# A change to a kernel

A Trainium2 kernel in Tile for eight cores. Each change is traced through the code before it is run; then its result is given, and at the end why.

## The inputs

From the reference program:

~~~python
kernel_name = 'mk_conv_seq_d2_conv_nchw512_r4_034d18'
~~~

The reference program's inputs, by name, type and shape, before any split over the cores:

~~~text
x: bfloat16 [32, 128, 32, 32]
L0_conv_W_theta: bfloat16 [64, 128]
L0_conv_b_theta: bfloat16 [64]
L0_conv_W_phi: bfloat16 [64, 128]
L0_conv_b_phi: bfloat16 [64]
L0_conv_W_fuse: bfloat16 [128, 128]
L0_conv_b_fuse: bfloat16 [128]
L1_conv_gn_w: bfloat16 [128]
L1_conv_gn_b: bfloat16 [128]
L1_conv_q_w: bfloat16 [128, 128]
L1_conv_q_b: bfloat16 [128]
L1_conv_k_w: bfloat16 [128, 128]
L1_conv_k_b: bfloat16 [128]
L1_conv_v_w: bfloat16 [128, 128]
L1_conv_v_b: bfloat16 [128]
L1_conv_p_w: bfloat16 [128, 128]
L1_conv_p_b: bfloat16 [128]
~~~

## The kernel

This version passes the check below.

~~~python
import numpy as np
import concourse.bass as bass
import concourse.tile as tile
from concourse import mybir
from concourse.libnrt import get_dma_mask_from_physical
from concourse.replica_groups import logical_to_physical_core_id
BF = mybir.dt.bfloat16
F32 = mybir.dt.float32
ALU = mybir.AluOpType
ACTF = mybir.ActivationFunctionType
ET = mybir.EngineType
N_CORES = 8
NIMG = 4
C = 128
HW = 1024
NK = HW // 128
EPS = 1e-5
GROUPS = [(0, 3), (3, 3), (6, 2)]
NHALF = 3
LAST_GROUPS = [(0, 2), (2, 2), (4, 1), (5, 1), (6, 1), (7, 1)]
ASIDE = [(0, 1, 2)] * 5 + [(0, 1), (), ()]
CHUNKS = {3: 2, 2: 4, 1: 8}
def steps_of(groups):
    return [(g, k, CHUNKS[n]) for g, (_, n) in enumerate(groups) for k in range(0, NK, CHUNKS[n])]
SUM_LO, SUM_HI = 2.0 ** -80, 2.0 ** 80
def input_shard_spec():
    return {"x": (("core_a", "core_b", "hbm"), None, None, None)}
def kernel(tc: tile.TileContext, ins: dict, outs: list) -> None:
    nc = tc.nc
    x = ins["x"]
    out = outs[0]
    xv = x.rearrange("n c h w -> n c (h w)")
    ov = out.rearrange("n c h w -> c n (h w)")
    with (
        tc.tile_pool(name="const", bufs=1) as cp,
        tc.tile_pool(name="xp", bufs=1) as xp,
        tc.tile_pool(name="work", bufs=2) as wp,
        tc.tile_pool(name="pp", bufs=4) as pp,
        tc.tile_pool(name="small", bufs=4) as sp,
        tc.tile_pool(name="turn", bufs=4) as tp,
        tc.psum_pool(name="ps_s", bufs=2) as ps_s,
        tc.psum_pool(name="ps_o", bufs=2) as ps_o,
        tc.psum_pool(name="ps_m", bufs=2) as ps_m,
    ):
        xs = [xp.tile([C, HW], BF, name=f"x{i}") for i in range(NIMG)]
        def ld(eng, name, shape, src):
            t = cp.tile(shape, BF, name=name)
            eng.dma_start(out=t[:], in_=src)
            return t
        col = lambda ap: ap.rearrange("(p o) -> p o", o=1)
        w_th = ld(nc.sync, "w_th", [64, C], ins["L0_conv_W_theta"][:, :])
        w_ph = ld(nc.sync, "w_ph", [64, C], ins["L0_conv_W_phi"][:, :])
        nc.sync.dma_start(out=xs[0][:, 0:512], in_=xv[0][:, 0:512])
        w_fu = ld(nc.sync, "w_fu", [C, C], ins["L0_conv_W_fuse"][:, :])
        nc.sync.dma_start(out=xs[0][:, 512:HW], in_=xv[0][:, 512:HW])
        warm = cp.tile([C, 512], BF, name="warm")
        nc.vector.memset(warm[:], 0.0)
        ident = cp.tile([C, C], BF, name="ident")
        nc.vector.memset(ident[:], 1.0)
        nc.gpsimd.affine_select(out=ident[:], in_=ident[:], compare_op=ALU.is_equal, fill=0.0,
                                base=0, pattern=[[-1, C]], channel_multiplier=1)
        b_th = ld(nc.gpsimd, "b_th", [64, 1], col(ins["L0_conv_b_theta"]))
        b_fu = ld(nc.gpsimd, "b_fu", [C, 1], col(ins["L0_conv_b_fuse"]))
        nc.sync.dma_start(out=xs[1][:], in_=xv[1])
        w_q = ld(nc.sync, "w_q", [C, C], ins["L1_conv_q_w"][:, :])
        w_k = ld(nc.sync, "w_k", [C, C], ins["L1_conv_k_w"][:, :])
        w_v = ld(nc.sync, "w_v", [C, C], ins["L1_conv_v_w"][:, :])
        w_p = ld(nc.gpsimd, "w_p", [C, C], ins["L1_conv_p_w"][:, :])
        gn_w = ld(nc.gpsimd, "gn_w", [C, 1], col(ins["L1_conv_gn_w"]))
        gn_b = ld(nc.gpsimd, "gn_b", [C, 1], col(ins["L1_conv_gn_b"]))
        q_b = ld(nc.gpsimd, "q_b", [C, 1], col(ins["L1_conv_q_b"]))
        v_b = ld(nc.gpsimd, "v_b", [C, 1], col(ins["L1_conv_v_b"]))
        p_b = ld(nc.gpsimd, "p_b", [C, 1], col(ins["L1_conv_p_b"]))
        for i in range(2, NIMG):
            nc.sync.dma_start(out=xs[i][:], in_=xv[i])
        gmat = cp.tile([C, C // 4, 4], F32, name="gmat")
        nc.vector.memset(gmat[:], 0.25)
        nc.gpsimd.affine_select(out=gmat[:], in_=gmat[:], compare_op=ALU.is_ge, fill=0.0,
                                base=0, pattern=[[-4, C // 4], [0, 4]], channel_multiplier=1)
        nc.gpsimd.affine_select(out=gmat[:], in_=gmat[:], compare_op=ALU.is_ge, fill=0.0,
                                base=3, pattern=[[4, C // 4], [0, 4]], channel_multiplier=-1)
        gmatb = cp.tile([C, C], BF, name="gmatb")
        vts = []
        for i in range(3):
            vt = cp.tile([C, NK, C + 1], BF, name=f"vt{i}")
            nc.vector.memset(vt[:, :, C:C + 1], 1.0)
            vts.append(vt)
        ones = cp.tile([C, 1], BF, name="ones")
        nc.vector.memset(ones[:], 1.0)
        mhalf = cp.tile([C, 1], F32, name="mhalf")
        nc.vector.memset(mhalf[:], -0.5)
        gnw_f = cp.tile([C, 1], F32, name="gnw_f")
        gnb_f = cp.tile([C, 1], F32, name="gnb_f")
        bfu_f = cp.tile([C, 1], F32, name="bfu_f")
        def mm(o, l, r, start=True, stop=True, **k):
            return nc.tensor.matmul(o, l, r, start=start, stop=stop, **k)
        def misc(shape, dt=F32):
            return ps_m.tile(shape, dt, name="misc")
        wps = ps_o.tile([C, 512], F32, name="o")
        def busy(n):
            for _ in range(n):
                mm(wps[:, 0:256], warm[:, 0:C], warm[:, 0:256])
        def combined(wl, wr, nm):
            ps = misc([C, C])
            mm(ps[:], wl[:], wr[:])
            t = cp.tile([C, C], BF, name=nm)
            nc.vector.tensor_copy(out=t[:], in_=ps[:])
            return t
        def combined_bias(w, b, nm, add=None):
            ps = misc([C, 1])
            mm(ps[:], w[:], b[:])
            t = cp.tile([C, 1], F32, name=nm)
            if add is None:
                nc.vector.tensor_copy(out=t[:], in_=ps[:])
            else:
                nc.vector.tensor_tensor(out=t[:], in0=ps[:], in1=add[:], op=ALU.add)
            return t
        def transposed(w, nm):
            ps = misc([C, C], BF)
            nc.tensor.transpose(ps[:], w[:], ident[:])
            t = cp.tile([C, C], BF, name=nm)
            nc.vector.tensor_copy(out=t[:], in_=ps[:])
            return t
        L0 = {}
        L1 = {}
        def l1_weights():
            nc.gpsimd.tensor_copy(out=gmatb[:], in_=gmat[:].rearrange("p a b -> p (a b)"))
            for d, b in ((bfu_f, b_fu), (gnw_f, gn_w), (gnb_f, gn_b)):
                nc.gpsimd.tensor_copy(out=d[:], in_=b[:])
            L1.update(at=combined(w_q, w_k, "at1"), scale=float(C) ** -0.5)
            yield
            L1.update(ab=combined_bias(w_k, q_b, "ab1"))
            wpT = transposed(w_p, "wpT")
            yield
            L1.update(wv=combined(w_v, wpT, "wv1"), bo=combined_bias(wpT, v_b, "bo1", add=p_b))
            yield
        vcnt = [0]
        recips = cp.tile([C, 2 * NIMG, NK], F32, name="recips")
        class Unit:
            def __init__(self, L, layer, i):
                self.L, self.layer, self.i = L, layer, i
                self.groups = LAST_GROUPS if layer == 1 and i == NIMG - 1 else GROUPS
                self.steps = steps_of(self.groups)
                self.vt = vts[vcnt[0] % 3]
                self.n = vcnt[0]
                self.aside = ASIDE[self.n]
                vcnt[0] += 1
                self.P, self.O, self.T = {}, {}, {}
            def begin(self, src, resid, res):
                self.src, self.resid, self.res = src, resid, res
                if self.layer == 0:
                    self.st = sp.tile([C, len(self.groups), 6], F32, name="st")
                self.y = wp.tile([C, HW], BF, name="y", bufs=2)
                self.on = wp.tile([C, NK, C], BF, name="on", bufs=2)
            def queries(self, g):
                q0, n = GROUPS[g]
                v = self.src[:, q0 * 128:(q0 + n) * 128]
                if g in self.aside:
                    return v.rearrange("p (a q i) -> p q a i", a=4, q=n)
                return v.rearrange("p (q a i) -> p q a i", a=4, q=n)
            def prep_y(self, g):
                q0, n = GROUPS[g]
                sl = slice(q0 * 128, (q0 + n) * 128)
                ps = misc([C, n * 128])
                mm(ps[:], self.L["at"][:], self.queries(g))
                nc.vector.tensor_scalar(out=self.y[:, sl], in0=ps[:],
                                        scalar1=self.L["ab"][:, 0:1], scalar2=None, op0=ALU.add)
            def prep_v(self, h):
                ps = misc([C, 4, C])
                for j in range(4):
                    k = 4 * h + j
                    mm(ps[:, j, :], self.src[:, k * 128:(k + 1) * 128], self.L["wv"][:])
                nc.vector.tensor_copy(out=self.vt[:, 4 * h:4 * h + 4, 0:C], in_=ps[:])
            def first_y(self):
                w, e = 256, GROUPS[0][1] * 128
                s0, s1 = (ps_s.tile([C, 2, 512], F32, name="s") for _ in range(2))
                v = self.queries(0)
                mm(s0[:, 0, 0:w], self.L["at"][:], v[:, 0:2])
                mm(s1[:, 0, 0:e - w], self.L["at"][:], v[:, 2:3])
                nc.scalar.activation(self.y[:, 0:w], s0[:, 0, 0:w], ACTF.Identity, bias=self.L["ab"][:, 0:1])
                nc.vector.tensor_scalar(out=self.y[:, w:e], in0=s1[:, 0, 0:e - w],
                                        scalar1=self.L["ab"][:, 0:1], scalar2=None, op0=ALU.add)
            def first_v(self, h):
                ps = misc([C, 2, C])
                for j in range(2):
                    k = 2 * h + j
                    mm(ps[:, j, :], self.src[:, k * 128:(k + 1) * 128], self.L["wv"][:])
                nc.vector.tensor_copy(out=self.vt[:, 2 * h:2 * h + 2, 0:C], in_=ps[:])
            def first_scores(self):
                w = GROUPS[0][1] * 128
                p = pp.tile([C, 2, w], BF, name="p")
                for k in range(2):
                    s = ps_s.tile([C, 2, 512], F32, name="s")[:, 0, 0:w] if k else ps_o.tile([C, w], F32, name="o")[:]
                    mm(s, self.src[:, k * 128:(k + 1) * 128], self.y[:, 0:w])
                    nc.scalar.activation(p[:, k], s, ACTF.Exp, scale=self.L["scale"])
                    self.first_v(k)
                self.P[0] = p
            def scores(self, st):
                g, k0, kn = self.steps[st]
                q0, n = self.groups[g]
                w = n * 128
                s = ps_s.tile([C, 2, 512], F32, name="s")
                for j in range(kn):
                    k = k0 + j
                    o = s[:, j // (kn // 2), (j % (kn // 2)) * w:(j % (kn // 2) + 1) * w]
                    mm(o, self.src[:, k * 128:(k + 1) * 128], self.y[:, q0 * 128:q0 * 128 + w])
                p = pp.tile([C, kn, w], BF, name="p")
                sv = s[:, :, 0:w] if kn == 2 else s[:].rearrange("p a (b w) -> p (a b) w", w=w)
                nc.scalar.activation(p[:], sv, ACTF.Exp, scale=self.L["scale"])
                self.P[st] = p
            def av(self, st, within=None):
                g, k0, kn = self.steps[st]
                q0, n = self.groups[g]
                if k0 == 0:
                    self.O[g] = ps_o.tile([C, n, C + 1], F32, name="o")
                p, o = self.P.pop(st), self.O[g]
                for j in range(kn):
                    k = k0 + j
                    for q in range(n):
                        mm(o[:, q, :], p[:, j, q * 128:(q + 1) * 128], self.vt[:, k, :],
                           start=(k == 0 and q == 0), stop=(k == NK - 1), skip_group_check=True)
                    if within and j == kn * 3 // 4 - 1:
                        within()
                if k0 + kn == NK:
                    self.norm(g)
            def last(self, st, late):
                g, k0, kn = self.steps[st]
                p = self.P.pop(st)
                s = ps_s.tile([C, 2, 512], F32, name="s")
                self.O[g] = o = s[:, 0:1, 0:C + 1]
                for k in range(kn):
                    mm(o[:, 0, :], p[:, k, :], self.vt[:, k, :], start=(k == 0), stop=(k == kn - 1))
                    if k == 1:
                        late()
                self.norm(g)
            def norm(self, g):
                q0, n = self.groups[g]
                o = self.O.pop(g)
                r = recips[:, self.n, q0:q0 + n]
                nc.vector.reciprocal(out=r, in_=o[:, :, C])
                if self.groups is LAST_GROUPS and g >= len(self.groups) - 2:
                    nc.scalar.activation(self.on[:, q0, :], o[:, 0, 0:C], ACTF.Identity, scale=r)
                    return
                nc.vector.tensor_tensor(
                    out=self.on[:, q0:q0 + n, :], in0=o[:, :, 0:C],
                    in1=r.unsqueeze(2).to_broadcast([C, n, C]), op=ALU.mult)
            def turn(self, g):
                q0, n = self.groups[g]
                w = 32 * n
                t = tp.tile([C, 4, w], BF, name="t")
                nc.vector.transpose(t[:].rearrange("p b (q i) -> p q b i", q=n),
                                    self.on[:, q0:q0 + n, :].rearrange("p q (b j) -> p q b j", b=4))
                scr = nc.dram_tensor(f"turn{self.n}_{g}", [C, 4, w], BF, kind="Internal")
                nc.sync.dma_start(out=scr[:, :, :], in_=t[:])
                self.T[g] = scr
            def back(self, g):
                scr = self.T[g]
                q0, n = self.groups[g]
                w = 32 * n
                d = tp.tile([C, 4, w], BF, name="d")
                for b in range(4):
                    nc.sync.dma_start(out=d[32 * b:32 * b + 32], in_=scr[:, b, :].rearrange("(a j) r -> j a r", a=4))
                rb = tp.tile([C, 4 * w], F32, name="rb")
                nc.gpsimd.tensor_tensor(out=rb[:], in0=self.resid[:, q0 * 128:(q0 + n) * 128],
                                        in1=self.L["bo"][:, 0:1].to_broadcast([C, 4 * w]), op=ALU.add)
                self.T[g] = d, rb
            def add(self, g):
                d, rb = self.T.pop(g)
                nc.gpsimd.tensor_tensor(out=self.res(g), in0=d[:].rearrange("p a r -> p (a r)"), in1=rb[:],
                                        op=ALU.add)
            def stats(self, g):
                nc.vector.bn_stats(out=self.st[:, g, :], in_=self.res(g))
            def post(self, g):
                q0, n = self.groups[g]
                sl = slice(q0 * 128, (q0 + n) * 128)
                t = misc([C, n * 128], BF)
                for q in range(n):
                    nc.tensor.transpose(t[:, q * 128:(q + 1) * 128], self.on[:, q0 + q, :], ident[:])
                nc.vector.scalar_tensor_tensor(
                    out=self.res(g), in0=t[:], scalar=self.L["bo"][:, 0:1], in1=self.resid[:, sl],
                    op0=ALU.add, op1=ALU.add)
                if self.layer == 0:
                    self.stats(g)
        def group_norm(x1, st, split=False):
            mv = sp.tile([C, 3], F32, name="mv")
            nc.vector.bn_aggr(out=mv[:, 0:2], in_=st[:])
            nc.vector.tensor_scalar(out=mv[:, 2:3], in0=mv[:, 0:1], scalar1=-1.0, scalar2=None, op0=ALU.mult)
            nc.vector.scalar_tensor_tensor(out=mv[:, 1:2], in0=mv[:, 0:1], scalar=mv[:, 0:1],
                                           in1=mv[:, 1:2], op0=ALU.mult, op1=ALU.add)
            if split:
                parts = sp.tile([C, 3, 3], BF, name="parts")
                nc.vector.tensor_copy(out=parts[:, 0, :], in_=mv[:])
                yield
                rest = sp.tile([C, 3], F32, name="rest")
                nc.vector.tensor_tensor(out=rest[:], in0=mv[:], in1=parts[:, 0, :], op=ALU.subtract)
                nc.vector.tensor_copy(out=parts[:, 1, :], in_=rest[:])
                yield
                nc.vector.tensor_tensor(out=parts[:, 2, :], in0=rest[:], in1=parts[:, 1, :], op=ALU.subtract)
            yield
            g = sp.tile([C, 3], F32, name="g")
            if split:
                ps = misc([C, 3, 3])
                mm(ps[:], gmatb[:], parts[:])
                yield
                nc.vector.tensor_reduce(out=g[:], in_=ps[:].rearrange("p s c -> p c s"), op=ALU.add,
                                        axis=mybir.AxisListType.X)
            else:
                ps = misc([C, 3])
                mm(ps[:], gmat[:].rearrange("p a b -> p (a b)"), mv[:])
                yield
                nc.vector.tensor_copy(out=g[:], in_=ps[:])
            var = sp.tile([C, 1], F32, name="var")
            nc.vector.scalar_tensor_tensor(out=var[:], in0=g[:, 0:1], scalar=g[:, 2:3],
                                           in1=g[:, 1:2], op0=ALU.mult, op1=ALU.add)
            rs = sp.tile([C, 1], F32, name="rs")
            nc.vector.tensor_scalar(out=var[:], in0=var[:], scalar1=0.0, scalar2=EPS, op0=ALU.max, op1=ALU.add)
            nc.gpsimd.tensor_tensor(out=rs[:], in0=var[:], in1=mhalf[:], op=ALU.pow)
            yield
            a = sp.tile([C, 1], F32, name="a")
            nc.vector.tensor_tensor(out=a[:], in0=rs[:], in1=gnw_f[:], op=ALU.mult)
            nb = sp.tile([C, 1], F32, name="nb")
            nc.vector.scalar_tensor_tensor(out=nb[:], in0=g[:, 0:1], scalar=a[:, 0:1],
                                           in1=gnb_f[:], op0=ALU.mult, op1=ALU.subtract)
            h = wp.tile([C, HW], BF, name="h")
            nc.vector.tensor_scalar(out=h[:], in0=x1[:], scalar1=a[:, 0:1], scalar2=nb[:, 0:1],
                                    op0=ALU.mult, op1=ALU.subtract)
            yield h
        x1s = [xp.tile([C, HW], BF, name=f"x1_{i}") for i in range(NIMG)]
        PIECES = [(i, q0 * 128, n * 128) for i in range(NIMG - 1) for q0, n in GROUPS]
        PIECES += [(NIMG - 1, q0 * 128, 256) for q0 in range(0, NK, 2)]
        HALVED = range(len(PIECES) - NHALF, len(PIECES))
        gather = [xp.tile([C, N_CORES, w], BF, name=f"ga{j}") for j, (_, _, w) in enumerate(PIECES)]
        flag = cp.tile([1, 1], F32, name="flag")
        flags = cp.tile([1, N_CORES, 1], F32, name="flags")
        def check_sums():
            f = sp.tile([C, 2 * NIMG * NK], F32, name="f")
            ok = sp.tile([C, 2 * NIMG * NK], BF, name="ok")
            rv = recips[:].rearrange("p u q -> p (u q)")
            nc.vector.tensor_scalar(out=f[:], in0=rv, scalar1=1.0 / SUM_HI, scalar2=None, op0=ALU.is_ge)
            nc.vector.scalar_tensor_tensor(out=ok[:], in0=rv, scalar=1.0 / SUM_LO, in1=f[:],
                                           op0=ALU.is_le, op1=ALU.mult)
            return ok
        def count(ok):
            ps = misc([1, 2 * NIMG * NK])
            mm(ps[:], ones[:], ok[:])
            nc.vector.tensor_reduce(out=flag[:], in_=ps[:], op=ALU.min, axis=mybir.AxisListType.X)
        with tc.manual_schedule(engines={ET.PE, ET.DVE, ET.Activation, ET.Pool, ET.SP}), \
             tc.collective(replica_groups=[list(range(N_CORES))],
                           shared_outs=[g[:] for g in gather] + [flags[:]], sems=len(PIECES) + NHALF + 2) as cc:
            FAR = {p: len(PIECES) + j for j, p in enumerate(HALVED)}
            LOCAL, FLAG = len(PIECES) + NHALF, len(PIECES) + NHALF + 1
            LATE = len(PIECES) - 2
            def part(t):
                return lambda g: t[:, GROUPS[g][0] * 128:(GROUPS[g][0] + GROUPS[g][1]) * 128]
            def own(u):
                def at(g):
                    q0, n = u.groups[g]
                    for piece, (pi, c0, w) in enumerate(PIECES):
                        if pi == u.i and c0 <= q0 * 128 < c0 + w:
                            return gather[piece][:, 0, q0 * 128 - c0:(q0 + n) * 128 - c0]
                return at
            def send(piece):
                now = len(GROUPS) <= piece < LATE
                for arm in tc.SwitchCoreId([ET.Pool, ET.SP] if now else [ET.Pool]):
                    rank, base, dst, masks = routes(arm)
                    if rank == 0:
                        cc.wait_entry_barrier(synchronizes=[gather[piece][:, 1:8, :]])
                        if now:
                            store(piece, masks)
                    else:
                        far = rank >= 4 and piece in FAR
                        cc.remote_dma(gather[piece][:, rank, :], gather[piece][:, 0, :],
                                      remote_sem=cc.sems[FAR[piece] if far else piece],
                                      pid=dst % 8, routing_id=arm.pa.rid,
                                      dma_engine_mask=masks[rank], local_sem=cc.sems[LOCAL])
            def routes(arm):
                rank = arm.logical % 8
                base = arm.logical - rank
                node = arm.pa.node_id
                dst = logical_to_physical_core_id(base, node)
                masks = {r: get_dma_mask_from_physical(logical_to_physical_core_id(base + r, node), dst)
                         for r in range(1, 8)}
                return rank, base, dst, masks
            def store(piece, masks):
                i, c0, w = PIECES[piece]
                halves = [(piece, 0, 4), (FAR[piece], 4, 8)] if piece in FAR else [(piece, 0, 8)]
                for sem, r0, r1 in halves:
                    first = max(r0, 1)
                    total = sum(masks[r].bit_count() for r in range(first, r1))
                    cc.wait_inc(cc.sems[sem], total, acquire=[gather[piece][:, first:r1, :]])
                    nc.sync.dma_start(out=ov.rearrange("c (r i) f -> c r i f", r=8)[:, r0:r1, i, c0:c0 + w],
                                      in_=gather[piece][:, r0:r1, :])
            def stores(piece):
                for arm in tc.SwitchCoreId([ET.Pool, ET.SP]):
                    rank, base, dst, masks = routes(arm)
                    if rank == 0:
                        store(piece, masks)
            def finish():
                for arm in tc.SwitchCoreId([ET.Pool, ET.SP]):
                    rank, base, dst, masks = routes(arm)
                    if rank == 0:
                        for piece in range(LATE, len(PIECES)):
                            store(piece, masks)
                    else:
                        cc.wait_inc(cc.sems[LOCAL], len(PIECES) * masks[rank].bit_count(),
                                    acquire_for_writing=[g[:, 0, :] for g in gather], block_collective=True)
            def deliver(u, g):
                q0, n = u.groups[g]
                for piece, (pi, c0, w) in enumerate(PIECES):
                    if pi == u.i and c0 <= q0 * 128 < c0 + w:
                        if (q0 + n) * 128 == c0 + w:
                            send(piece)
                            return piece
            order = [(0, 0), (0, 1), (0, 2), (1, 0), (0, 3), (1, 1), (1, 2), (1, 3)]
            l0 = {}
            def begin(u, h=None):
                if u.layer == 0:
                    u.begin(xs[u.i], xs[u.i], part(x1s[u.i]))
                    l0[u.i] = u
                else:
                    u.begin(h, x1s[u.i], own(u))
            gns, normed = {}, {}
            def norm(u, k, split=False):
                if k == 0:
                    gns[u.i] = group_norm(x1s[u.i], l0[u.i].st, split)
                h = next(gns[u.i])
                if k == 5:
                    normed[u.i] = h
            def plan(n):
                at, after = ({st: [] for st in range(len(units[n].steps))} for _ in range(2))
                inside = {}
                u = units[n]
                if n == 0:
                    w = l1_weights()
                    for st in (2, 3, 4):
                        at[st].append(lambda: next(w))
                else:
                    at[0].append(lambda: u.prep_v(1))
                    at[2 if n > 0 else 3].append(lambda: u.prep_y(2))
                if n + 1 < len(units):
                    nx = units[n + 1]
                    if nx.layer == 0:
                        at[5].append(lambda: begin(nx))
                    else:
                        if nx.i not in gns:
                            at[0].append(lambda: norm(nx, 0))
                            inside[2] = lambda: norm(nx, 3)
                            after[2].append(lambda: norm(nx, 4))
                        at[4].append(lambda: norm(nx, 5))
                        at[5].append(lambda: begin(nx, normed[nx.i]))
                    early = n + 2 < len(units) and n >= 3 and units[n + 2]
                    if early and early.layer == 1 and early.i < NIMG - 1:
                        at[3].append(lambda: norm(early, 0, True))
                        at[4].append(lambda: norm(early, 1))
                        at[5].append(lambda: norm(early, 2))
                        inside[7] = lambda: norm(early, 3)
                        after[7].append(lambda: norm(early, 4))
                    at[6].append(lambda: nx.prep_y(0))
                    at[7].append(lambda: nx.prep_v(0))
                    at[8].append(lambda: nx.prep_y(1))
                return at, after, inside
            def delivered(u, g, n, st):
                piece = deliver(u, g)
                if piece is not None and piece < len(GROUPS):
                    turned.append((due(4, (7, 9, 15)[piece]), lambda n2, st2: stores(piece)))
                    turned.sort(key=lambda e: e[0])
            units = [Unit(L0 if layer == 0 else L1, layer, i) for layer, i in order]
            u0 = units[0]
            busy(11)
            wact = sp.tile([C, 1], F32, name="wact")
            nc.scalar.activation(wact[:], warm[:, 0:1], ACTF.Exp)
            L0.update(at=combined(w_th, w_ph, "at0"), bo=bfu_f, scale=0.125)
            busy(1)
            L0.update(ab=combined_bias(w_ph, b_th, "ab0"))
            u0.begin(xs[0], xs[0], part(x1s[0]))
            l0[0] = u0
            u0.first_y()
            L0["wv"] = transposed(w_fu, "wv0")
            busy(2)
            u0.first_scores()
            u0.scores(1)
            u0.prep_y(1)
            u0.av(0)
            u0.scores(2)
            u0.prep_v(1)
            u0.av(1)
            u0.scores(3)
            u0.prep_y(2)
            pend = []
            turned = []
            def due(n, st):
                while n + 1 < len(units) and st >= len(units[n].steps):
                    st -= len(units[n].steps)
                    n += 1
                return n * 16 + min(st, len(units[n].steps) - 1)
            for n, u in enumerate(units):
                nxt = units[n + 1] if n + 1 < len(units) else None
                at, after, inside = plan(n)
                NS = len(u.steps)
                for st in range(2 if n == 0 else 0, NS):
                    if st + 2 < NS:
                        u.scores(st + 2)
                    elif nxt is not None:
                        nxt.scores(st + 2 - NS)
                    for f in at[st]:
                        f()
                    def post():
                        if pend and pend[0][2] <= (n, st):
                            pu, pg, _ = pend.pop(0)
                            pu.post(pg)
                            if pu.layer == 1:
                                delivered(pu, pg, n, st)
                    while turned and turned[0][0] <= n * 16 + st:
                        _, f = turned.pop(0)
                        f(n, st)
                    if nxt is None and st == NS - 1:
                        u.last(st, post)
                        for g in (len(u.groups) - 2, len(u.groups) - 1):
                            u.post(g)
                        deliver(u, g)
                        break
                    if nxt is not None or st < 2:
                        post()
                    for f in after[st]:
                        f()
                    g, k0, kn = u.steps[st]
                    ending = nxt is None and st >= 2 and pend
                    block = ending and u.groups[pend[0][1]][1] == 1
                    u.av(st, within=post if ending and not block else inside.get(st))
                    if block and st + 3 <= NS:
                        post()
                    if k0 + kn == NK and g in u.aside:
                        def added(n2, st2, u=u, g=g):
                            u.add(g)
                            if u.layer == 1:
                                delivered(u, g, n2, st2)
                        lag = 9 if u.layer else 8
                        turned.append((due(n, st + 1), lambda n2, st2, u=u, g=g: u.turn(g)))
                        turned.append((due(n, st + 4), lambda n2, st2, u=u, g=g: u.back(g)))
                        turned.append((due(n, st + lag), added))
                        if u.layer == 0:
                            turned.append((due(n, st + lag + 1), lambda n2, st2, u=u, g=g: u.stats(g)))
                        turned.sort(key=lambda e: e[0])
                    elif k0 + kn == NK:
                        lag = 1 if nxt is None and st + 3 < NS else 2
                        pend.append((u, g, (n, st + lag) if st + lag < NS else (n + 1, st + lag - NS)))
            count(check_sums())
            inc = cc.remote_dma_broadcast_einops(flags[:], flag[:], remote_sem=cc.sems[FLAG],
                                                 repeat="R p c -> S p R c")
            finish()
            cc.wait_inc(cc.sems[FLAG], inc, acquire=[flags[:]])
        low = sp.tile([1, 1], F32, name="low")
        bad = sp.tile([1, 1], mybir.dt.int32, name="bad")
        nc.vector.tensor_reduce(out=low[:], in_=flags[:].rearrange("p r c -> p (r c)"), op=ALU.min,
                                axis=mybir.AxisListType.X)
        nc.vector.tensor_scalar(out=bad[:], in0=low[:], scalar1=float(C) - 0.5, scalar2=None, op0=ALU.is_lt)
        cond = nc.values_load(bad[:], min_val=0, max_val=1)
        def safe_layer(L, src, resid, dst):
            y = wp.tile([C, HW], BF, name="y", bufs=2)
            vt = vts[0]
            for h in range(2):
                sl = slice(h * 512, (h + 1) * 512)
                ps = misc([C, 512])
                mm(ps[:], L["at"][:], src[:, sl])
                nc.vector.tensor_scalar(out=y[:, sl], in0=ps[:], scalar1=L["ab"][:, 0:1], scalar2=None,
                                        op0=ALU.add)
                ps = misc([C, 4, C])
                for j in range(4):
                    k = 4 * h + j
                    mm(ps[:, j, :], src[:, k * 128:(k + 1) * 128], L["wv"][:])
                nc.vector.tensor_copy(out=vt[:, 4 * h:4 * h + 4, 0:C], in_=ps[:])
            with tc.For_i(0, HW, 128) as q:
                sl = bass.ds(q, 128)
                yq = sp.tile([C, C], BF, name="yq")
                nc.vector.tensor_copy(out=yq[:], in_=y[:, sl])
                s = ps_s.tile([C, 2, 512], F32, name="s")
                for h in range(2):
                    mm(s[:, h, :], yq[:], src[:, h * 512:(h + 1) * 512])
                m = sp.tile([C, 1], F32, name="m")
                nc.vector.tensor_reduce(out=m[:], in_=s[:], op=ALU.max, axis=mybir.AxisListType.XY)
                nc.vector.tensor_scalar(out=m[:], in0=m[:], scalar1=-L["scale"], scalar2=None, op0=ALU.mult)
                p = pp.tile([C, HW], BF, name="p")
                nc.scalar.activation(p[:], s[:].rearrange("p a b -> p (a b)"), ACTF.Exp,
                                     bias=m[:, 0:1], scale=L["scale"])
                t = misc([C, HW], BF)
                for k in range(NK):
                    nc.tensor.transpose(t[:, k * 128:(k + 1) * 128], p[:, k * 128:(k + 1) * 128], ident[:])
                pt = pp.tile([C, HW], BF, name="p")
                nc.vector.tensor_copy(out=pt[:], in_=t[:])
                o = ps_o.tile([C, C + 1], F32, name="o")
                for k in range(NK):
                    mm(o[:], pt[:, k * 128:(k + 1) * 128], vt[:, k, :], start=(k == 0), stop=(k == NK - 1))
                r = sp.tile([C, 1], F32, name="r")
                nc.vector.reciprocal(out=r[:], in_=o[:, C:C + 1])
                on = sp.tile([C, C], BF, name="on1")
                nc.vector.tensor_scalar(out=on[:], in0=o[:, 0:C], scalar1=r[:, 0:1], scalar2=None, op0=ALU.mult)
                t = misc([C, C], BF)
                nc.tensor.transpose(t[:], on[:], ident[:])
                nc.vector.scalar_tensor_tensor(out=dst[:, sl], in0=t[:], scalar=L["bo"][:, 0:1],
                                               in1=resid[:, sl], op0=ALU.add, op1=ALU.add)
        with tc.If(cond != 0, preferred_fallthrough_block=False):
            res = pp.tile([C, NIMG, HW], BF, name="sres", bufs=1)
            xt = pp.tile([C, HW], BF, name="sx", bufs=1)
            x1t = pp.tile([C, HW], BF, name="sx1", bufs=1)
            x2t = pp.tile([C, HW], BF, name="sx2", bufs=1)
            with tc.For_i(0, NIMG, 1) as i:
                nc.sync.dma_start(out=xt[:], in_=x[bass.ds(i, 1)].rearrange("n c h w -> (n c) (h w)"))
                safe_layer(L0, xt, xt, x1t)
                st = sp.tile([C, 2, 6], F32, name="st2")
                for h in range(2):
                    nc.vector.bn_stats(out=st[:, h, :], in_=x1t[:, h * 512:(h + 1) * 512])
                safe_layer(L1, list(group_norm(x1t, st))[-1], x1t, x2t)
                nc.vector.tensor_copy(out=res[:, bass.ds(i, 1), :], in_=x2t[:].unsqueeze(1))
            ga = wp.tile([C, N_CORES, NIMG * HW], BF, name="safe", bufs=1)
            with tc.collective(replica_groups=[list(range(N_CORES))], shared_outs=[ga[:]], sems=1) as cc:
                inc = cc.remote_dma_broadcast_einops(ga[:], res[:].rearrange("p i f -> p (i f)"),
                                                     remote_sem=cc.sems[0], repeat="R p f -> S p R f")
                cc.wait_inc(cc.sems[0], inc, acquire=[ga[:]])
                nc.sync.dma_start(out=ov, in_=ga[:].rearrange("p r (i f) -> p (r i) f", i=NIMG))
~~~

## The check

Each version is built for the chip and then run in the instruction-level simulator with its race detector on. The run must end, and the outputs must be finite and agree with the reference within bounds. A version can fail by a data race, a semaphore race, a deadlock, NaN or inf, wrong values, a read of memory that it has not written, or a refusal by the build. The simulator fills memory that was never written with NaN and refuses most reads of bytes that still belong to an earlier tile. Tile gives a tile its slot at its first write; tiles of one tag take their slots in the order in which the code first writes them, while other ready work may be reordered; a deadlock over slots is found when the kernel is built. The race detector takes semaphore waits and drains, with what follows from them, as order. Queue order serves between TensorE's matmuls and transposes, except in the row-tile case below; on another engine it does not order a compute instruction's write after an earlier compute instruction's read, whatever the distance. It also counts as data races, when nothing orders them, two engines on one PSUM bank and 32-partition quadrant, reads included; two matmuls from different row tiles of one tiling mode into one bank and quadrant; and two Pool instructions in which different Q7 cores both read or both write the same 16 partitions, the cores being counted from each operand's start partition. A wait on an engine's compute instruction covers its earlier compute instructions. Most reads of SBUF or PSUM bytes last written under another tensor's name are refused, padding included.

## Change 1, to the kernel above

~~~diff
--- before.py
+++ after.py
@@ -450,14 +450,11 @@
                         at[5].append(lambda: begin(nx, normed[nx.i]))
                     early = n + 2 < len(units) and n >= 3 and units[n + 2]
                     if early and early.layer == 1 and early.i < NIMG - 1:
-                        at[3].append(lambda: norm(early, 0, True))
-                        at[4].append(lambda: norm(early, 1))
-                        at[5].append(lambda: norm(early, 2))
-                        inside[7] = lambda: norm(early, 3)
-                        after[7].append(lambda: norm(early, 4))
-                    at[6].append(lambda: nx.prep_y(0))
-                    at[7].append(lambda: nx.prep_v(0))
-                    at[8].append(lambda: nx.prep_y(1))
+                        at[1].append(lambda: norm(early, 0, True))
+                        at[2].append(lambda: norm(early, 1))
+                        at[3].append(lambda: norm(early, 2))
+                        inside[5] = lambda: norm(early, 3)
+                        after[5].append(lambda: norm(early, 4))
                 return at, after, inside
             def delivered(u, g, n, st):
                 piece = deliver(u, g)
~~~

### Trace

1. The diff has one hunk, in `plan(n)`.
 - The five `norm(early, ...)` hooks move two steps earlier: `at[3]/at[4]/at[5]` become `at[1]/at[2]/at[3]`, and `inside[7]`/`after[7]` become `inside[5]`/`after[5]`. They touch the `small` tags `mv`, `parts`, `rest`, `g`, `var`, `rs` and the PSUM tag `misc`.
 - Three hooks disappear without replacement: `nx.prep_y(0)` at step 6, `nx.prep_v(0)` at step 7 and `nx.prep_y(1)` at step 8. They touch `y` (tag `y`, 2 slots), the shared `vts[0..2]` and `misc`.

2. Moved norms: which units use them? `order` gives units 0:(0,0), 1:(0,1), 2:(0,2), 3:(1,0), 4:(0,3), 5:(1,1), 6:(1,2), 7:(1,3). With `n >= 3`, `early.layer == 1` and `early.i < 3`, n=3 picks unit 5 (image 1) and n=4 picks unit 6 (image 2). At n=5 the candidate is image 3, which is excluded.

3. Are the statistics ready at the earlier step? `GROUPS` has chunks 2, 2, 4, so a unit has 4+4+2 = 10 steps, 0 to 9. Group 2 ends at st=9, and the layer-0 statistics are queued at `due(n, st + lag + 1)` with lag 8, which is `due(n, 18)`, or step 8 of the next unit. For image 1 (unit 1) that is n=2, step 8, before n=3, step 1. For image 2 (unit 2) it is n=3, step 8, before n=4, step 1. All of `st` and all of `x1s` have been written in program order when `bn_aggr` is traced, so this suspicion closes.

4. Does the generator order survive? With `split=True` the yields fall after `parts[:,0]`, after `parts[:,1]`, after `parts[:,2]`, after the matmul, after `pow`, and then at `h`. Calls 0, 1, 2 come at steps 1, 2, 3, call 3 inside `av(5)`, and call 4 in `after[5]`. The loop runs `for f in after[st]: f()` before `u.av(st, within=...)`. So within step 5, `after[5]` is called first and `inside[5]` second.

5. Does that swap the meaning of the two calls? The generator ignores k except at 0 and 5. The call from `after[5]` advances it to the matmul yield, and the call from `inside[5]` advances it through `pow`. The order is the same one the old step 7 had, and the fifth `next` still leaves the generator just short of `h`. `at[4]` in the next unit, `norm(nx, 5)`, then yields `h`. This closes by the generator itself.

6. Does `inside[5]` run? At n=3 and n=4, `nxt` is not None, so `ending` is falsy and `inside.get(st)` is passed. Step 5 has kn=2, and `j == kn * 3 // 4 - 1` is j == 0, so `within()` fires once.

7. Do the moved tiles disturb a pool? At n=4, `norm(nx, 5)` at step 4 reads `g` and `rs` of unit 5, while unit 6 has started its own `mv`, `parts` and `rest` at steps 1 to 3. Those tags have 4 slots, and unit 6's `g` is first written in step 5, after unit 5's last read is traced in step 4. No wait cycle arises here.

8. Removed hooks: who else calls `prep_y(0)`, `prep_y(1)` and `prep_v(0)` for units 1 to 7? Direct calls outside `plan` exist only on `u0`: `u0.first_y()`, `u0.prep_y(1)`, `u0.prep_v(1)`, `u0.prep_y(2)`, with `first_scores` calling `first_v`. In `plan`, what remains for n > 0 is `at[0]`: `u.prep_v(1)` and `at[2]`: `u.prep_y(2)`. So for units 1 to 7 nothing writes `y[:, 0:768]`, and nothing writes the unit's own k = 0..3 in `vt`.

9. Does `begin` write anything? `self.y = wp.tile([C, HW], BF, name="y", bufs=2)` only names a tile. There is no memset and no copy.

10. The first trip by hand: in unit 0, NS = 10. At st=5, `begin(nx)` names unit 1's `y`. At st=8, `st + 2 < NS` is 10 < 10, false, so `nxt.scores(0)` runs. Step 0 is (g=0, k0=0, kn=2) with q0=0 and w=384, and both matmuls take `self.y[:, q0 * 128:q0 * 128 + w]`, that is `y[:, 0:384]` of unit 1. At st=9, `nxt.scores(1)` reads the same columns.

11. Could an earlier write in program order cover those bytes under that name? Unit 1's only write to its `y` is `prep_y(2)`, traced at n=1, st=2, on columns 768:1024. It comes after the reads and in other columns. At st=8 of unit 0 the new tile has had no write, so it has not even been given a slot by one. Whatever slot it lands in holds either nothing or an earlier tile's data: unit 0's `y` is the only other tile of the tag so far. The suspicion is followed to a failure: the matmul's moving operand is unwritten memory.

12. The values half: `vt` of unit 1 is `vts[1]`. Only its ones column is set by `nc.vector.memset(vt[:, :, C:C + 1], 1.0)`. `av(0)` in unit 1 reads `self.vt[:, k, :]` for k=0 and 1, whose 128 value columns have not been written by anyone. This second unwritten read is met later than the `y` read. For units 3 and up the same buffer would hold an older unit's values in k = 0..3, so wrong values would follow there too.

13. The middle group: `scores(4)` of unit 1 reads `y[:, 384:768]`, which `prep_y(1)` used to write. It is unwritten as well. In unit 7, `LAST_GROUPS` reads columns 0:256 at step 0, with the same lack.

14. Weighing. The moved norms close on order and slots. The removed producers are certain on every schedule, since no reordering can supply a write that is not in the program. The first one met is the score matmul of unit 1 on `y[:, 0:384]`, traced at step 8 of unit 0, before any non-finite number could reach an output. A refusal by the build over a tile read before its first write is possible, but the fault is still the read of memory that was never written. NaN in the outputs would be only its consequence. The forecast is a failure by an unwritten read.

Verdict before the run: it reads memory that it has not written, or goes out of bounds (chance of passing: 2 in 100).

### Result

The version read memory that it had not written, or went out of bounds.

~~~text
concourse.bass_interp.WorkerFailure: Worker process crashed during simulation: 1 (exit code 1), 2 (exit code 1), 3 (exit code 1), 4 (exit code 1), 5 (exit code 1), 6 (exit code 1), 7 (exit code 1), 8 (exit code 1)
Worker 1 raised RuntimeError: Attempt to read data for sbuf tensor y_368 (id: 78) accessed memory that's uninitialized
(The other workers' errors are in this exception's `raised`, and on stderr.)
~~~

## Trying a fix

Trace steps 8 to 10 found this fault. Worker 1's tensor `y_368` is likely unit 1's `y`, read by `nxt.scores(0)`. Restoring all three removed calls also supplies the `vt` columns and middle `y` group of steps 12 and 13; the earlier norms can stay.

~~~diff
--- before.py
+++ after.py
@@ -456,4 +456,7 @@
                         inside[5] = lambda: norm(early, 3)
                         after[5].append(lambda: norm(early, 4))
+                    at[6].append(lambda: nx.prep_y(0))
+                    at[7].append(lambda: nx.prep_v(0))
+                    at[8].append(lambda: nx.prep_y(1))
                 return at, after, inside
             def delivered(u, g, n, st):
~~~

Every later unit again has its `y` and first `vt` half written before `scores` and `av` read them. The new risk is the early norm: its statistics are complete at step 8 of the preceding unit, its matmul follows the third `parts` write, and its `misc` tile is drained within step 5, before `prep_y(0)` takes another. The four-slot `small` tags leave room, so a hidden second fault looks unlikely. Chance of passing: 95 in 100.

The patched version passed the check.

The run confirms that restoring the three calls cures the fault, and that the five moved norm hooks pass alongside them in the simulator; the patched version was not run on a chip. No order is added beyond what the kernel had before the change. The patch gives up the removal of the three calls, and no run tested any of them alone. The same calls could stand at another step after `begin(nx)` and before their first readers, which was not run.

## Why change 1 failed

The rule that decides the case comes from the check and the message: a tile's bytes must be written before they are read, and a tile that is only named holds no data. Before the change the three `prep` hooks protected these reads, each running before the scores or `av` that need its data. A chip would be harmed too, because the code gives those query columns no values at all, so the scores would come from whatever the slot held (not run).

The trace in hindsight. The forecast was right, and by the real cause. Steps 8 to 11 decided it: no other caller of the removed producers, then a score matmul ahead of any write to its columns.

Step 12 is false in "For units 3 and up the same buffer would hold an older unit's values in k = 0..3". Buffers go by `vcnt[0] % 3`, so only units 3 and 6 reuse `vts[0]`, which unit 0 filled through `first_v`. Units 4 and 7 use `vts[1]` and unit 5 `vts[2]`, whose k = 0..3 values no unit writes in the failing version.

The missing `prep_v(0)` is restored in the patched version too, though no run showed its fault by itself. The pass bears out in the simulator what steps 3 to 7 found on the earlier norms.

To carry over. When a change to a software-pipelined schedule drops hooks, list for each dropped producer its remaining callers and the column ranges they write, then find the first consumer of the uncovered range.
